# A change to a kernel

A Trainium2 kernel in raw Bass. Each change is traced through the code before it is run; then its result is given, and at the end why.

## The inputs

The reference program's inputs, by name, type and shape:

~~~text
x: float32 [128, 64, 128]
ctx_1024: float32 [128, 64, 128]
mask_BxSxS2_bf1: bool [128, 64, 64]
g_xattn: float32 [4]
g_ffn: float32 [4]
L0_xattn_Wq: float32 [128, 1024]
L0_xattn_Wk: float32 [128, 1024]
L0_xattn_Wv: float32 [128, 1024]
L0_xattn_Wo: float32 [1024, 128]
L0_ffn_W_sw: float32 [128, 8]
L0_ffn_b_sw: float32 [8]
L0_ffn_W1: float32 [8, 128, 512]
L0_ffn_b1: float32 [8, 512]
L0_ffn_W2: float32 [8, 512, 128]
L0_ffn_b2: float32 [8, 128]
L1_xattn_wq: float32 [128, 128]
L1_xattn_bq: float32 [128]
L1_xattn_wk: float32 [128, 128]
L1_xattn_bk: float32 [128]
L1_xattn_wv: float32 [128, 128]
L1_xattn_bv: float32 [128]
L1_xattn_wo: float32 [128, 128]
L1_xattn_bo: float32 [128]
L1_ffn_w1: float32 [512, 128]
L1_ffn_b1: float32 [512]
L1_ffn_w2: float32 [128, 512]
L1_ffn_b2: float32 [128]
L2_xattn_Wq: float32 [128, 128]
L2_xattn_bq: float32 [128]
L2_xattn_Wk: float32 [128, 128]
L2_xattn_bk: float32 [128]
L2_xattn_Wv: float32 [128, 128]
L2_xattn_bv: float32 [128]
L2_xattn_Wo: float32 [128, 128]
L2_xattn_bo: float32 [128]
L2_ffn_router_kernel_DE: float32 [128, 8]
L2_ffn_kernel_gating_EDF: float32 [8, 128, 256]
L2_ffn_kernel_up_EDF: float32 [8, 128, 256]
L2_ffn_kernel_down_EFD: float32 [8, 256, 128]
L3_xattn_Wq: float32 [128, 128]
L3_xattn_bq: float32 [128]
L3_xattn_Wk: float32 [128, 128]
L3_xattn_bk: float32 [128]
L3_xattn_Wv: float32 [128, 128]
L3_xattn_bv: float32 [128]
L3_xattn_Wo: float32 [128, 128]
L3_xattn_bo: float32 [128]
L3_ffn_Wg: float32 [128, 8]
L3_ffn_W1: float32 [8, 128, 512]
L3_ffn_b1: float32 [8, 512]
L3_ffn_W2: float32 [8, 512, 128]
L3_ffn_b2: float32 [8, 128]
~~~

## The kernel

This version passes the check below. Parts that the changes do not touch are left out, as marked.

~~~python
from contextlib import ExitStack
import numpy as np
import concourse.bass as bass
from concourse import mybir
P = 128
ALU = mybir.AluOpType
ACT = mybir.ActivationFunctionType
F32 = mybir.dt.float32
BF16 = mybir.dt.bfloat16
U8 = mybir.dt.uint8
I32 = mybir.dt.int32
U32 = mybir.dt.uint32
AX = mybir.AxisListType
BATCH, SEQ, D = 128, 64, 128
TOKENS = BATCH * SEQ
TILES = TOKENS // P
HEADS = 16
EXPERTS = 8
CAP = TOKENS // EXPERTS
FF = 512
FF2 = 256
SLOTS = 512
SUB = SLOTS // P
SLOT_TILES = TOKENS // SLOTS
REGION = TOKENS + SLOTS
TOP2_TILES = 2 * TOKENS // SLOTS + EXPERTS
PAD_ROWS = TOP2_TILES * SLOTS
BATCH_TILES = 8
LN_EPS = 1e-5
# ... lines 30 to 36 stand in the diff
    c[:, C_IDENT:C_IDENT + P] = np.eye(P)
    c[:, C_TRI:C_TRI + P] = np.triu(np.ones((P, P)))
    c[:, C_ONES:C_ONES + P] = 1.0
    for j in range(4):
        c[:, C_JMASK + j] = (np.arange(P) % 32) // 8 == j
# ... lines 42 to 48 stand in the diff
        self.counts = {}
    def live(self, s):
        return self.i is not None or 0 <= self.t - s < self.items
    def par(self, s, buffers=2):
        return (self.t - s) % buffers
    def item(self, s):
        return self.t - s if self.i is None else self.i * self.unroll + (self.t - s)
    def done(self, s):
        if self.i is None:
            return max(0, min(self.t - s + 1, self.items))
# ... lines 59 to 64 stand in the diff
        return self.eng.to_reg(self.i * (self.unroll // items) + (self.t - s + 1) // items)
    def landed(self, s, dmas=1):
        if self.i is None:
            return 16 * dmas * ((self.t - s) // 2 + 1) if self.t >= s else 0
        return self.eng.to_reg(self.i * (8 * dmas * self.unroll) + 16 * dmas * ((self.t - s) // 2 + 1))
def pipeline(eng, items, depth, emit, unroll=2):
    first = -(-depth // unroll) * unroll
    for t in range(first):
        emit(Step(eng, items, t))
    with eng.Fori(0, (items - first) // unroll) as i:
        for k in range(unroll):
            emit(Step(eng, items, first + k, i, unroll, depth))
    for t in range(items, items + depth - 1):
        emit(Step(eng, items, t))
def wait(eng, sem, count):
    if not (isinstance(count, int) and count <= 0):
        eng.wait_ge(sem, count)
class Phase:
    def __init__(self, nc, ctx, name):
        self.nc, self.ctx, self.name = nc, ctx, name
        self.held = []
        ctx.callback(self.clear)
    def clear(self):
        self.nc.clear_and_free_semaphores(self.held)
        self.nc.all_engine_barrier()
    def sb(self, name, shape, dt=F32):
        return self.ctx.enter_context(self.nc.sbuf_tensor(f"{self.name}_{name}", shape, dt))
    def ps(self, name, shape, dt=F32):
        return self.ctx.enter_context(self.nc.psum_tensor(f"{self.name}_{name}", shape, dt))
    def sem(self, name):
        self.held.append(self.nc.alloc_semaphore(f"{self.name}_{name}"))
        return self.held[-1]
    def sems(self, names):
        return [self.sem(n) for n in names.split()]
def load_inputs(nc, g, t):
    with ExitStack() as ctx:
        ph = Phase(nc, ctx, "setup")
        gates_raw = ph.sb("gates_raw", [P, 8])
        loaded, tanh_done, gates_in = ph.sems("loaded tanh_done gates_in")
        block = ctx.enter_context(nc.Block())
        @block.sync
        def _(sp):
            sp.dma_start(gates_raw[:, 0:4], t["g_xattn"].partition_broadcast(P)).then_inc(gates_in, 16)
            sp.dma_start(gates_raw[:, 4:8], t["g_ffn"].partition_broadcast(P)).then_inc(gates_in, 16)
            sp.dma_start(g.const[:, :], t["consts"]).then_inc(loaded, 16)
            sp.dma_start(g.x[:, :, :], t["x"].rearrange("(t p) d -> p t d", p=P)).then_inc(loaded, 16)
            sp.wait_ge(loaded, 32)
        @block.scalar
        def _(act):
            act.wait_ge(gates_in, 32)
            nc.scalar.activation(g.gate[:, :], gates_raw[:, :], ACT.Tanh).then_inc(tanh_done, 1)
        @block.vector
        def _(dve):
            nc.vector.memset(g.neg_half[:, :], -0.5).then_inc(tanh_done, 1)
            nc.vector.memset(g.eps[:, :], LN_EPS).then_inc(tanh_done, 1)
            dve.wait_ge(loaded, 32)
            nc.vector.tensor_copy(g.const_bf[:, :], g.const[:, 0:384]).then_inc(tanh_done, 1)
class Head:
    def __init__(self, ph, g, rows, ks, own):
        self.g, self.rows, self.ks, self.own = g, rows, ks, own
# ... lines 125 to 128 left out
        self.index_done, self.terms_done, self.combined = ph.sems("index_done terms_done combined")
        self.partly = [ph.sem(f"partly{k}") for k in range(ks + own - 1)]
    def gather(self, nc, pool, t, s, ready, count):
        g, n0, n2 = self.g, t.done(s), t.done(s + 2)
# ... lines 133 to 144 left out
    def combine(self, nc, pool, t, s, ready, count):
        g, n1, n2 = self.g, t.done(s), t.done(s + 1)
        landed = t.landed(s, 2 * self.ks)
        tiles = bass.ds(t.item(s) * 2, 2)
        xs = g.x[:, tiles, :]
# ... lines 150 to 168 left out
        self.g, self.w, self.bias, self.kind, self.slots, self.tiles = g, w, bias, kind, slots, tiles
# ... lines 170 to 173 left out
        self.st, self.mv = ph.sb("tail_st", [P, 2, tiles, 6]), ph.sb("tail_mv", [P, 2, tiles, 2])
        self.var_eps, self.rstd = ph.sb("tail_var_eps", [P, 2, tiles]), ph.sb("tail_rstd", [P, 2, tiles])
        self.prod = ph.sb("products", [P, tiles, EXPERTS, D])
        self.rev, self.base = ph.sb("rev", [P, EXPERTS]), ph.sb("slot_base", [P, EXPERTS])
        self.rest, self.cand = ph.sb("rest", wide), ph.sb("cand", wide)
        self.topv, self.best = ph.sb("topv", narrow), ph.sb("best", narrow)
        self.hot = [ph.sb(f"hot{k}", wide) for k in range(self.ks)]
        self.chosen, self.before, self.of_batch = ph.sb("chosen", wide, BF16), ph.sb("before", [P, EXPERTS], BF16), ph.sb("of_batch", [P, EXPERTS])
# ... lines 182 to 185 left out
        self.rows = ph.sb("rows_out", [P, 2, tiles, D])
# ... lines 187 to 193 left out
        self.ph, self.steps = ph, {}
# ... lines 195 to 220 left out
        g, par, k = self.g, t.par(s), self.tiles
        out = s + 5 + self.nb
        n0, n2, n3 = t.done(s), t.done(s + 2), t.done(s + 3)
# ... lines 224 to 274 left out
    def count(self, nc, pe, t, s, bank):
        tri, ones = self.g.const_bf[:, C_TRI:C_TRI + P], self.g.const_bf[:, C_ONES:C_ONES + P]
        chosen = self.chosen[:, :, :].rearrange("p t e -> p (t e)")
        n = BATCH_TILES * EXPERTS
        nc.tensor.matmul(bank[:, 0:n], tri, chosen, start=True, stop=False)
        for shift in range(EXPERTS, n, EXPERTS):
            nc.tensor.matmul(bank[:, shift:n], ones, chosen[:, 0:n - shift], start=False, stop=False)
        nc.tensor.matmul(bank[:, 0:n], ones, self.before[:, :].unsqueeze(1).broadcast_to([P, BATCH_TILES, EXPERTS]),
                         start=False, stop=True).then_inc(self.counted, 1)
    def read_counts(self, nc, dve, t, s, bank, neighbour=None):
# ... lines 285 to 293 left out
        g, k, V = self.g, self.tiles, nc.vector
        n0, n1, n3 = t.done(s), t.done(s + 1), t.done(s + 3)
# ... lines 296 to 396 left out
def attention_narrow(nc, g, name, gate_col, wq, bq, wk, bk, wv, bv, wo, bo, kind, mask=None, head=None, tail=None):
    ITEMS, TPI = TILES // 2, 2
    SCALE = float(1.0 / np.sqrt(np.float32(8)))
    folded = kind == "masked"
    with ExitStack() as ctx:
        ph = Phase(nc, ctx, name)
        head = head and Head(ph, g, *head)
        tail = tail and Tail(ph, g, *tail, 2)
        wq_s, wk_s, wv_s = ph.sb("wq", [P, D]), ph.sb("wk", [P, D]), ph.sb("wv", [P, 2, 64])
        wo_s = ph.sb("wo", [P, 2, 2, D]) if folded else ph.sb("wo", [P, D])
        bq_s, bk_s = ph.sb("bq", [P, 1]), ph.sb("bk", [P, 1])
        bv_s, bo_s = ph.sb("bv", [P, 64]), ph.sb("bo", [1, D])
        bq_scaled, bk_masked = ph.sb("bq_scaled", [P, 1]), ph.sb("bk_masked", [P, 4])
        ctx_t = ph.sb("ctx_t", [P, 2, 256])
        st, mv = ph.sb("st", [P, 2, TPI, 6]), ph.sb("mv", [P, 2, TPI, 2])
        var_eps, rstd = ph.sb("var_eps", [P, 2, TPI]), ph.sb("rstd", [P, 2, TPI])
        xn, xn_t = ph.sb("xn", [P, 2, TPI, D]), ph.sb("xn_t", [P, 2, 256])
        q_t, k_t = ph.sb("q_t", [P, 2, 256]), ph.sb("k_t", [P, 2, 4, 256])
        val = ph.sb("val", [P, 2, 4, 8, 18])
        prob = ph.sb("prob", [P, 2, 4, TPI, 4, 64])
        top = ph.sb("top", [P, 4, TPI, 4])
        prob_t = ph.sb("prob_t", [P, 16, P])
        recip = ph.sb("recip", [P, TPI, 8, 2])
# ... lines 420 to 423 left out
        S = ph.ps("S", [P, 4, TPI, 4, 64])
        PT = ph.ps("PT", [P, 2, 512])
        A, B = ph.ps("A", [P, 512]), ph.ps("B", [P, 512])
        weights_in, ready = ph.sem("weights_in"), ph.sem("ready")
        ctx_in = [ph.sem(f"ctx_in{k}") for k in range(2)]
# ... lines 429 to 436 left out
        block = ctx.enter_context(nc.Block())
        LOADED = 16 * (9 + (mask is not None) + folded)
        READY = 5 + (mask is not None)
        UNROLL = tail.nb if tail else 2
        DEPTH = 8
        ident = g.const[:, C_IDENT:C_IDENT + P]
# ... lines 443 to 463 left out
            def step(t):
                done_v = t.done(4)
                if t.live(2):
                    wait(sp, v_filled, done_v)
                    sp.dma_start(ctx_t[:, t.par(2), :], g.ctx_t[:, bass.ds(t.item(2) * 256, 256)]).then_inc(
                        ctx_in[t.par(2)], 16)
# ... lines 470 to 477 left out
        def _(pool):
            F = 2 if head else 0
# ... lines 480 to 677 left out
        def _(pe):
            def step(t):
# ... lines 680 to 731 left out
                if ranks_next:
# ... lines 733 to 735 left out
                    bank_read((v_drained, n5), (wo_drained if folded else ot_drained, n7), (counts_read, ranks_before))
                    tail.count(nc, pe, t, 8, A[:, 256:512])
                if t.live(4):
                    pe.wait_ge(ready, READY)
                    wait(pe, xt_drained, n2)
                    bank_read((v_drained, n5), (wo_drained if folded else ot_drained, n7))
# ... lines 742 to 747 left out
                if t.live(7) and not folded:
                    pe.wait_ge(ready, READY)
                    wait(pe, ot_drained, n7)
                    wait(pe, qk_drained, n3)
                    bank_read((o_drained, n6), (wo_drained, n8))
# ... lines 753 to 761 left out
                if t.live(6):
                    pe.wait_ge(ready, READY)
                    wait(pe, o_drained, n6)
                    wait(pe, v_drained, n4)
                    bank_read((xt_drained, n2), (wo_drained if folded else ot_drained, n7), (counts_read, ranks))
# ... lines 767 to 780 left out
                if t.live(5):
                    pe.wait_ge(ready, READY)
                    wait(pe, pt_drained[2], n5)
                    wait(pe, pt_drained[3], n5)
                    wait(pe, v_drained, n5)
                    if folded:
                        wait(pe, qk_drained, n3)
                    else:
                        wait(pe, wo_drained, n7)
                    bank_read((qk_drained, n3), (o_drained, n6))
                    for tile in range(2):
                        for b in range(2):
                            for hp in range(8):
                                col = 144 * tile + 18 * hp
                                last = nc.tensor.matmul(
                                    B[64 * b:64 * b + 64, col:col + 18],
                                    prob_t[:, 4 * (hp // 2) + 2 * tile + hp % 2, 64 * b:64 * b + 64],
# ... lines 798 to 803 stand in the diff
    with ExitStack() as ctx:
        ph = Phase(nc, ctx, "l0")
        tail = Tail(ph, g, *router, 1)
        wq_s, wk_s = ph.sb("wq", [P, 8, P]), ph.sb("wk", [P, 8, P])
        wv_s, wo_s = ph.sb("wv", [P, 2, 512]), ph.sb("wo", [P, 8, D])
        ctx_t = ph.sb("ctx_t", [P, 2, P])
        st, mv = ph.sb("st", [P, 2, 6]), ph.sb("mv", [P, 2, 2])
        var_eps, rstd = ph.sb("var_eps", [P, 2]), ph.sb("rstd", [P, 2])
        xn, xn_t = ph.sb("xn", [P, 2, D]), ph.sb("xn_t", [P, 2, P])
        q_t, k_t = ph.sb("q_t", [P, 2, 8, P]), ph.sb("k_t", [P, 2, 8, P])
        val = ph.sb("val", [P, 2, 2, 8, 64])
        prob = ph.sb("prob", [P, 2, 8, 2, 64])
        top, total, recip = ph.sb("top", [P, 2, 8]), ph.sb("total", [P, 2, 8, 2]), ph.sb("recip", [P, 8, 2])
        prob_t = ph.sb("prob_t", [P, 8, P])
        ctx_out, ctx_out_t = ph.sb("ctx_out", [P, 8, 2, 64]), ph.sb("ctx_out_t", [P, 8, P])
        S, O = ph.ps("S", [P, 2, 8, 64]), ph.ps("O", [P, 2, 8, 64])
# ... lines 820 to 823 left out
        weights_in, ready, zeroed, rows_zeroed, first_zeroed = ph.sems("weights_in ready zeroed rows_zeroed first_zeroed")
        UNROLL = tail.nb
        tail.slots_clear = (first_zeroed, 16 * DEPTH)
        ctx_in = [ph.sem(f"ctx_in{k}") for k in range(2)]
        (stats_part, stats_done, eps_done, rstd_done, xn_done, s_filled, s_drained, top_done, prob_ready,
         total_done, o_filled, recip_done, o_drained) = ph.sems(
            "stats_part stats_done eps_done rstd_done xn_done s_filled s_drained top_done prob_ready "
            "total_done o_filled recip_done o_drained")
        BANKS = [[("q0", 3), ("v0", 4), ("pt1", 5)], [("q1", 3), ("v1", 4), ("wo", 7)],
                 [("k0", 3), ("xt", 2), ("ot0", 6)], [("k1", 3), ("pt0", 5), ("ot1", 6)]]
        filled = {n: ph.sem(n + "_filled") for uses in BANKS for n, _ in uses}
        drained = {n: ph.sem(n + "_drained") for uses in BANKS for n, _ in uses}
        where = {n: b for b, uses in enumerate(BANKS) for n, _ in uses}
        ident = g.const[:, C_IDENT:C_IDENT + P]
        block = ctx.enter_context(nc.Block())
        @block.sync
        def _(sp):
            sp.dma_start(wq_s[:, :, :], t_in["L0_wq"].rearrange("d (c n) -> d c n", c=8)).then_inc(weights_in, 16)
            sp.dma_start(wk_s[:, :, :], t_in["L0_wk"].rearrange("d (c n) -> d c n", c=8)).then_inc(weights_in, 16)
            sp.dma_start(wv_s[:, :, :], t_in["L0_wv"]).then_inc(weights_in, 16)
            sp.dma_start(wo_s[:, :, :], t_in["L0_wo"].rearrange("(c p) d -> p c d", p=P)).then_inc(weights_in, 16)
            tail.load(sp)
            sp.wait_ge(zeroed, 1)
            def step(t):
                values = t.done(4)
                if t.live(2):
                    wait(sp, filled["v1"], values)
                    sp.dma_start(ctx_t[:, t.par(2), :], g.ctx_t[:, bass.ds(t.item(2) * P, P)]).then_inc(ctx_in[t.par(2)], 16)
                if t.i is None and t.t < DEPTH:
                    sp.dma_start(first_v[t.t], zeros[:, :]).then_inc(first_zeroed, 16)
                if t.live(0):
                    sp.dma_start(slots_v[bass.ds(t.item(0), 1)].rearrange("n p a -> (n p) a"), zeros[:, 0:slots_v.shape[2]]).then_inc(
                        rows_zeroed, 16)
            pipeline(sp, ITEMS, DEPTH, step)
            sp.wait_ge(rows_zeroed, 16 * ITEMS)
        @block.gpsimd
        def _(pool):
            def step(t):
                n0 = t.done(0)
                if t.live(0):
                    pool.wait_ge(ready, 1)
                    wait(pool, stats_done, n0)
                    nc.gpsimd.tensor_tensor(var_eps[:, t.par(0):t.par(0) + 1], mv[:, t.par(0), 1:2], g.eps[:, 0:1],
                                            ALU.add).then_inc(eps_done, 1)
                    pool.wait_ge(ready, 1)
                    wait(pool, eps_done, n0)
                    nc.gpsimd.tensor_tensor(rstd[:, t.par(0):t.par(0) + 1], var_eps[:, t.par(0):t.par(0) + 1],
                                            g.neg_half[:, 0:1], ALU.pow).then_inc(rstd_done, 1)
                tail.pool(nc, pool, t, 8)
            pipeline(pool, ITEMS, 8 + tail.depth(), step, UNROLL)
            tail.finish(pool, ITEMS)
        @block.vector
        def _(dve):
# ... lines 877 to 880 left out
            def step(t):
                n0, n1, n2, n3, n4, n5, n6, n7 = (t.done(s) for s in range(8))
# ... lines 883 to 923 left out
                    nc.vector.scalar_tensor_tensor(xs, R[:, where["wo"], 0:D].unsqueeze(1), g.gate[:, 0:1], xs,
                                                   ALU.mult, ALU.add).then_inc(drained["wo"], 1)
# ... lines 926 to 1067 left out
        ph = Phase(nc, ctx, name)
# ... lines 1069 to 1076 left out
        expert, row, used = ph.sb("expert", [P, TOP2_TILES]), ph.sb("row", [P, TOP2_TILES]), ph.sb("used", [P, TOP2_TILES])
        end_row = ph.sb("end_row", [P, E], I32)
        TOT = ph.ps("TOT", [P, E])
        shifted, soft_ready, diff_ready, diff_exp, chained, counted, ends_known, rows_zeroed = ph.sems(
            "shifted soft_ready diff_ready diff_exp chained counted ends_known rows_zeroed")
        block = ctx.enter_context(nc.Block())
        V = nc.vector
        @block.sync
        def _(sp):
            if ks == 2:
                sp.wait_ge(ends_known, 1)
                for e in range(E):
                    end = sp.value_load(end_row[0:1, e:e + 1], min_val=PAD_ROWS, max_val=PAD_ROWS + E * REGION - SLOTS)
                    sp.dma_start(g.slots[bass.ds(end, SLOTS)].rearrange("(p s) d -> p s d", s=SUB), zero_rows[:, :, :]).then_inc(
                        rows_zeroed, 16)
                sp.wait_ge(rows_zeroed, 16 * E)
# ... lines 1093 to 1174 left out
        def _(act):
            if kind == "first":
                return
            act.wait_ge(shifted, 1)
            nc.scalar.activation(soft[:, :, :], soft[:, :, :], ACT.Exp).then_inc(soft_ready, 1)
            if ks == 2:
                act.wait_ge(shifted, 2)
                nc.scalar.activation(second[:, :], second[:, :], ACT.Exp).then_inc(soft_ready, 1)
                act.wait_ge(diff_ready, 1)
                nc.scalar.activation(second[:, :], second[:, :], ACT.Exp).then_inc(diff_exp, 1)
        @block.tensor
        def _(pe):
            if ks == 2:
                ones = g.const_bf[:, C_ONES:C_ONES + P]
                nc.tensor.matmul(TOT[:, :], ones, g.total_by_row[:, :], start=True, stop=True).then_inc(counted, 1)
# ... lines 1190 to 1193 left out
        ph = Phase(nc, ctx, "combine")
# ... lines 1195 to 1197 left out
        block = ctx.enter_context(nc.Block())
# ... lines 1199 to 1202 left out
        def _(pool):
            for n in range(GROUPS):
                if n >= 4:
                    pool.wait_ge(term_done, n - 3)
                for tile in range(n * GROUP, n * GROUP + GROUP):
                    pool.indirect_dma_start(got[:, n % 4, tile % GROUP, :], None, rows,
                                            bass.IndirectOffsetOnAxis(ap=g.get[0][:, tile:tile + 1], axis=0),
                                            bounds_check=rows.shape[0] - 1, oob_is_err=False).then_inc(arrived[n % 4], 16)
        @block.vector
        def _(dve):
            for n in range(GROUPS):
                dve.wait_ge(arrived[n % 4], 16 * GROUP * (n // 4 + 1))
                if n >= 2:
                    dve.wait_ge(added, n - 1)
                nc.vector.tensor_tensor(term[:, n % 2, :, :], got[:, n % 4, :, :],
                                        g.weight[0][:, tiles(n)].unsqueeze(2).broadcast_to([P, GROUP, D]), ALU.mult).then_inc(term_done, 1)
                dve.wait_ge(term_done, n + 1)
                nc.vector.tensor_tensor(g.x[:, tiles(n), :], g.x[:, tiles(n), :], term[:, n % 2, :, :], ALU.add).then_inc(added, 1)
        @block.sync
        def _(sp):
            for n in range(GROUPS):
                sp.wait_ge(added, n + 1)
                sp.dma_start(out_v[:, tiles(n), :], g.x[:, tiles(n), :]).then_inc(stored, 16)
            sp.wait_ge(stored, 16 * GROUPS)
def experts(nc, g, name, slots, rows, w1, b1, w2, b2, kind):
    dynamic = kind == "silu"
    ITEMS = TOP2_TILES if dynamic else SLOT_TILES
    DEPTH = 5
    FC = 2 if dynamic else 4
    C = ERF_C if kind == "gelu" else 1.0
    with ExitStack() as ctx:
        ph = Phase(nc, ctx, name)
        xs = ph.sb("xs", [P, 2, SUB, D])
# ... lines 1236 to 1241 left out
        X, Y, H = ph.ps("X", [P, 512]), ph.ps("Y", [P, 512]), ph.ps("H", [P, 4, 512])
# ... lines 1243 to 1248 left out
        block = ctx.enter_context(nc.Block())
# ... lines 1250 to 1382 left out
def bitlinear_ffn(nc, g, t_in):
    ITEMS, DEPTH, UNROLL = TILES // 2, 11, 4
    gate_col = 5
    with ExitStack() as ctx:
        ph = Phase(nc, ctx, "bit")
# ... lines 1388 to 1393 left out
        st, mv = ph.sb("st", [P, 2, 2, 6]), ph.sb("mv", [P, 2, 2, 2])
        var_eps, rstd = ph.sb("var_eps", [P, 2, 2]), ph.sb("rstd", [P, 2, 2])
        xn, hid = ph.sb("xn", [P, 4, 2, D]), ph.sb("hid", [P, 4, 2, FF])
        ssq, big = ph.sb("ssq", [P, 2, 4, 2]), ph.sb("big", [P, 2, 4, 2])
        root, unit, inv = ph.sb("root", [P, 2, 2]), ph.sb("unit", [P, 2, 2]), ph.sb("inv", [P, 2, 2])
        mult, deq = ph.sb("mult", [P, 2, 4, 2]), ph.sb("deq", [P, 2, 4, 2])
# ... lines 1400 to 1404 left out
        XT, H = ph.ps("XT", [P, 1024], BF16), ph.ps("H", [P, 2, FF])
        HT, Y, W = ph.ps("HT", [P, 8, P], BF16), ph.ps("Y", [P, 512]), ph.ps("W", [P, 512])
# ... lines 1407 to 1412 left out
        block = ctx.enter_context(nc.Block())
        V = nc.vector
        @block.sync
        def _(sp):
            sp.dma_start(w_raw[0][:, :], t_in["B_w1"]).then_inc(weights_in, 16)
            sp.dma_start(w_raw[1][:, :].rearrange("p (c d) -> p c d", c=4), t_in["B_w2"].rearrange("(c p) d -> p c d", p=P)).then_inc(
                weights_in, 16)
            sp.dma_start(b1_s[:, :], t_in["B_b1"].partition_broadcast(P)).then_inc(weights_in, 16)
            sp.dma_start(b2_s[:, :], t_in["B_b2"].partition_broadcast(P)).then_inc(weights_in, 16)
# ... lines 1422 to 1556 left out
        def _(act):
            def step(t):
# ... lines 1559 to 1571 left out
                if t.live(3):
# ... lines 1573 to 1575 left out
                    for k in range(2):
                        last = nc.scalar.activation(x_round[:, k, :], xn[:, t.par(3, 4), k, :], ACT.Identity, bias=magic[:, :],
                                                    scale=mult[:, 0, t.par(3, 4), k:k + 1])
# ... lines 1579 to 1591 left out
                if t.live(8):
# ... lines 1593 to 1595 left out
                    for k in range(2):
                        last = nc.scalar.activation(h_round[:, k, :], hid[:, t.par(8, 4), k, :], ACT.Identity, bias=magic[:, :],
                                                    scale=mult[:, 1, t.par(8, 4), k:k + 1])
# ... lines 1599 to 1601 left out
        def _(pe):
            pe.wait_ge(w_summed, 1)
            nc.tensor.matmul(W[:, 0:2], g.const[:, C_ONES:C_ONES + P], w_sum[:, :], start=True, stop=True).then_inc(w_totalled, 1)
            ident = g.const_bf[:, C_IDENT:C_IDENT + P]
            def step(t):
                n4, n5, n6, n9, n10, n11 = (t.done(s) for s in (4, 5, 6, 9, 10, 11))
                if t.live(4):
                    pe.wait_ge(ready, 1)
                    wait(pe, xq_done, n4)
                    wait(pe, xt_drained, n5)
# ... lines 1612 to 1614 left out
                if t.live(5):
                    pe.wait_ge(ready, 1)
                    wait(pe, xt_drained, n5)
                    wait(pe, h_read, n6)
# ... lines 1619 to 1639 left out
def build(nc, t, out):
    with ExitStack() as ctx:
        g = G()
        g.x = ctx.enter_context(nc.sbuf_tensor("x_stream", [P, TILES, D], F32))
        g.const = ctx.enter_context(nc.sbuf_tensor("const_table", [P, C_COLS], F32))
        g.const_bf = ctx.enter_context(nc.sbuf_tensor("const_bf", [P, 384], BF16))
        g.gate = ctx.enter_context(nc.sbuf_tensor("gates", [P, 8], F32))
        g.neg_half = ctx.enter_context(nc.sbuf_tensor("neg_half", [P, 8], F32))
        g.eps = ctx.enter_context(nc.sbuf_tensor("eps", [P, 8], F32))
        g.ctx_t = t["ctx_t"]
        g.slots = nc.dram_tensor("slots", [PAD_ROWS + EXPERTS * REGION, D], F32).ap()
        load_inputs(nc, g, t)
        def sb(name, shape, dt=F32):
            return ctx.enter_context(nc.sbuf_tensor(name, shape, dt))
        g.xn, g.logits = sb("xn_all", [P, TILES, D]), sb("logits", [P, TILES, EXPERTS])
        g.get = [sb(f"get{k}", [P, TILES], U32) for k in range(2)]
        g.weight = [sb(f"weight{k}", [P, TILES]) for k in range(2)]
        g.put = [sb(f"put{k}", [P, TILES], U32) for k in range(2)]
        g.keep, g.put_row = sb("keep", [P, TILES]), [sb(f"put_row{k}", [P, TILES]) for k in range(2)]
        g.tile_expert, g.tile_row = sb("tile_expert", [P, TOP2_TILES], I32), sb("tile_row", [P, TOP2_TILES], I32)
        g.total_by_row = sb("total_by_row", [P, EXPERTS], BF16)
        def moe(n, slots, kind, act_kind, col):
            rows = nc.dram_tensor(f"rows{n}", [PAD_ROWS if kind == "top2" else TOKENS, D], F32).ap()
            weigh(nc, g, f"weigh{n}", kind, col)
            experts(nc, g, f"experts{n}", slots, rows, t[f"F{n}_w1"], t.get(f"F{n}_b1"), t[f"F{n}_w2"], t.get(f"F{n}_b2"), act_kind)
            return rows
# ... lines 1666 to 1673 stand in the diff
        rows2 = moe(2, g.slots, "top2", "silu", 6)
        attention_narrow(nc, g, "l3", 3, t["L3_wq"], t["L3_bq"], t["L3_wk"], t["L3_bk"], t["L3_wv"], t["L3_bv"],
                         t["L3_wo"], t["L3_bo"], "stable", head=(rows2, 2, False), tail=(t["F3_wg"], None, "gated", first_rows))
        rows3 = moe(3, first_rows, "gated", "relu", 7)
# ... lines 1678 to 1684 stand in the diff
        return r.transpose(0, 2, 1, 3).reshape(w.shape[0], 2, -1)
    for n, p, tr in (("L1", "L1_xattn_w", True), ("L2", "L2_xattn_W", False), ("L3", "L3_xattn_W", True)):
        for m in "qkvo":
            w = a[p + m]
# ... lines 1689 to 1695 stand in the diff
    o["F3_wg"], o["F2_wg"] = a["L3_ffn_Wg"].T, a["L2_ffn_router_kernel_DE"].T
    for n in (0, 3):
        for m in ("W1", "b1", "W2", "b2"):
            o[f"F{n}_{m.lower()}"] = a[f"L{n}_ffn_{m}"]
        o[f"F{n}_b1"] = o[f"F{n}_b1"].reshape(EXPERTS, 4, P).transpose(0, 2, 1)
    o["F2_w1"] = np.concatenate([a["L2_ffn_kernel_gating_EDF"], a["L2_ffn_kernel_up_EDF"]], axis=2)
    o["F2_w2"] = a["L2_ffn_kernel_down_EFD"]
    o["B_w1"], o["B_w2"] = a["L1_ffn_w1"].T, a["L1_ffn_w2"].T
    o["B_b1"], o["B_b2"] = a["L1_ffn_b1"], a["L1_ffn_b2"]
    o["L2_wo"] = a["L2_xattn_Wo"].reshape(2, 64, D).transpose(1, 0, 2)
    return {k: np.ascontiguousarray(v) for k, v in o.items()}
def kernel(**inputs):
    import numpy as _np
    import concourse.bacc as _bacc
# ... lines 1710 to 1719 left out
~~~

## The check

Each version is built for the chip and then run in the instruction-level simulator with its race detector on. The run must end, and the outputs must be finite and agree with the reference within bounds. A version can fail by a data race, a semaphore race, a deadlock, NaN or inf, wrong values, a read of memory that it has not written, or a refusal by the build. The simulator fills memory that was never written with NaN and refuses most reads of bytes that still belong to an earlier tile. The race detector takes semaphore waits and drains, with what follows from them, as order. Queue order serves between TensorE's matmuls and transposes, except in the row-tile case below; on another engine it does not order a compute instruction's write after an earlier compute instruction's read, whatever the distance. It also counts as data races, when nothing orders them, two engines on one PSUM bank and 32-partition quadrant, reads included; two matmuls from different row tiles of one tiling mode into one bank and quadrant; and two Pool instructions in which different Q7 cores both read or both write the same 16 partitions, the cores being counted from each operand's start partition. A wait on an engine's compute instruction covers its earlier compute instructions. Most reads of SBUF or PSUM bytes last written under another tensor's name are refused, padding included.

## Change 1, to the kernel above

~~~diff
--- before.py
+++ after.py
@@ -30,7 +30,7 @@
 ERF_C = float(np.sqrt(2.0) / 1.41421)
 MAGIC = 1.5 * 2.0 ** 23
 BIG = 3.0e38
-C_IDENT, C_TRI, C_ONES, C_JMASK, C_ECOL, C_BLK, C_ITEM = 0, 128, 256, 384, 388, 396, 412
+C_IDENT, C_TRI, C_ONES, C_JMASK, C_ECOL, C_BLK, C_SUMS, C_ITEM = 0, 128, 256, 384, 388, 396, 412, 476
 C_COLS = C_ITEM + TOP2_TILES
 def constants():
     c = np.zeros((P, C_COLS), np.float32)
@@ -42,7 +42,14 @@
     c[:, C_ECOL:C_ECOL + EXPERTS] = np.arange(EXPERTS)
     c[:, C_BLK:C_BLK + 16] = np.arange(16) * SLOTS
     c[:, C_ITEM:] = np.arange(TOP2_TILES)
+    for a in range(2):
+        for h in range(2):
+            c[64 * h:64 * h + 64, C_SUMS + 32 * a + 8 * (2 * a + h):C_SUMS + 32 * a + 8 * (2 * a + h) + 8] = 1.0
     return c
+def top_selector():
+    row, col = np.arange(P)[:, None] % 32, np.arange(512)[None, :]
+    split, tile, j = row // 8, row % 8 // 4, row % 4
+    return -((split < 3) & (tile == col // 256) & (j == col % 256 // 64)).astype(np.float32)
 class Step:
     def __init__(self, eng, items, t, i=None, unroll=2, depth=None):
         self.eng, self.items, self.t, self.i, self.unroll, self.depth = eng, items, t, i, unroll, depth
@@ -59,6 +66,10 @@
         if s not in self.counts:
             self.counts[s] = self.eng.to_reg(self.i * self.unroll + (self.t - s + 1))
         return self.counts[s]
+    def count(self, s):
+        if self.i is None:
+            return max(0, self.t - s + 1)
+        return self.eng.to_reg(self.i * self.unroll + (self.t - s + 1))
     def batches(self, s, items):
         if self.i is None:
             return max(0, min(self.t - s + 1, self.items)) // items
@@ -798,6 +809,303 @@
                                     val[:, t.par(5), 2 * tile + b, hp, :], start=True, stop=True)
                     last.then_inc(o_filled, 1)
             pipeline(pe, ITEMS, DEPTH + 5 if tail else DEPTH, step, UNROLL)
+def attention_transposed(nc, g, name, gate_col, wq, bq, wk, bk, wv, bv, wo, bo, sel_in, head):
+    ITEMS, DEPTH, UNROLL = TILES // 2, 8, 4
+    SCALE = float(1.0 / np.sqrt(np.float32(8)))
+    with ExitStack() as ctx:
+        ph = Phase(nc, ctx, name)
+        head = Head(ph, g, *head)
+        wq_s, wk_s, wv_s, wo_s = ph.sb("wq", [P, D]), ph.sb("wk", [P, D]), ph.sb("wv", [P, 2, 64]), ph.sb("wo", [P, D])
+        bq_s, bk_s, bv_s, bo_s = ph.sb("bq", [P, 1]), ph.sb("bk", [P, 1]), ph.sb("bv", [P, 1]), ph.sb("bo", [1, D])
+        bq_scaled, bk_masked, bv_three = ph.sb("bq_scaled", [P, 1]), ph.sb("bk_masked", [P, 4]), ph.sb("bv_three", [P, 3])
+        bias, bias_rest = ph.sb("bias", [3, D]), ph.sb("bias_rest", [3, D])
+        bias_part, bias_rows = ph.sb("bias_part", [3, 3, D], BF16), ph.sb("bias_rows", [3, D], BF16)
+        sel_raw, sel = ph.sb("sel_raw", [P, 512]), ph.sb("sel", [P, 4, P], BF16)
+        ctx_t = ph.sb("ctx_t", [P, 4, 256])
+        st, mv = ph.sb("st", [P, 2, 2, 6]), ph.sb("mv", [P, 2, 2, 2])
+        var_eps, rstd = ph.sb("var_eps", [P, 2, 2]), ph.sb("rstd", [P, 2, 2])
+        xn, xn_t = ph.sb("xn", [P, 2, 2, D]), ph.sb("xn_t", [P, 2, 256])
+        q_t, k_m = ph.sb("q_t", [P, 4, 256]), ph.sb("k_m", [P, 4, 4, 4, 64])
+        val = ph.sb("val", [P, 2, 4, 4, 8, 8])
+        top, rest = ph.sb("top", [P, 4, 8]), ph.sb("rest", [P, 4, 8])
+        split, top_t = ph.sb("split", [P, 4, 4, 8], BF16), ph.sb("top_t", [P, P], BF16)
+        prob_t = ph.sb("prob_t", [P, 2, 4, 2, 2, P])
+        recip, out_t = ph.sb("recip", [P, 256]), ph.sb("out_t", [P, 2, 256])
+        X = ph.ps("X", [P, 4, 512])
+        A, B, C, W = ph.ps("A", [P, 512]), ph.ps("B", [P, 512]), ph.ps("C", [P, 512]), ph.ps("W", [P, 512])
+        (weights_in, ready, cleared, chained, bias_filled, stats_part, stats_done, eps_done, rstd_done, xn_done, a_filled, a_drained, qk_filled, qk_drained,
+         s_filled, top_done, hi_done, rest_done, mid_done, split_done, st_filled, prob_ready,
+         o_filled, recip_done, o_drained, w_filled, w_drained) = ph.sems(
+            "weights_in ready cleared chained bias_filled stats_part stats_done eps_done rstd_done xn_done a_filled a_drained qk_filled qk_drained "
+            "s_filled top_done hi_done rest_done mid_done split_done st_filled prob_ready "
+            "o_filled recip_done o_drained w_filled w_drained")
+        ctx_in = [ph.sem(f"ctx_in{k}") for k in range(4)]
+        block = ctx.enter_context(nc.Block())
+        ident = g.const[:, C_IDENT:C_IDENT + P]
+        LOADED, READY = 16 * 9, 1
+        def ctx_landed(t, s):
+            if t.i is None:
+                return 16 * ((t.t - s) // 4 + 1) if t.t >= s else 0
+            return t.eng.to_reg(t.i * 16 + 16 * ((t.t - s) // 4 + 1))
+        @block.sync
+        def _(sp):
+            sp.dma_start(wq_s[:, :], wq).then_inc(weights_in, 16)
+            sp.dma_start(wk_s[:, :], wk).then_inc(weights_in, 16)
+            sp.dma_start(wv_s[:, :, :], wv).then_inc(weights_in, 16)
+            sp.dma_start(wo_s[:, :], wo).then_inc(weights_in, 16)
+            sp.dma_start(bq_s[:, :], bq).then_inc(weights_in, 16)
+            sp.dma_start(bk_s[:, :], bk).then_inc(weights_in, 16)
+            sp.dma_start(bv_s[:, :], bv).then_inc(weights_in, 16)
+            sp.dma_start(bo_s[:, :], bo).then_inc(weights_in, 16)
+            sp.dma_start(sel_raw[:, :], sel_in).then_inc(weights_in, 16)
+            def step(t):
+                if t.live(1):
+                    wait(sp, a_filled, t.count(2))
+                    sp.dma_start(ctx_t[:, t.par(1, 4), :], g.ctx_t[:, bass.ds(t.item(1) * 256, 256)]).then_inc(
+                        ctx_in[t.par(1, 4)], 16)
+            pipeline(sp, ITEMS, DEPTH, step, UNROLL)
+        @block.gpsimd
+        def _(pool):
+            def step(t):
+                if t.live(0):
+                    head.gather(nc, pool, t, 0, ready, READY)
+                if t.live(1):
+                    head.combine(nc, pool, t, 1, ready, READY)
+                if t.live(2):
+                    pool.wait_ge(ready, READY)
+                    wait(pool, stats_done, t.done(2))
+                    nc.gpsimd.tensor_tensor(var_eps[:, t.par(2), :], mv[:, t.par(2), :, 1], g.eps[:, 0:2], ALU.add).then_inc(eps_done, 1)
+                    pool.wait_ge(ready, READY)
+                    wait(pool, eps_done, t.done(2))
+                    nc.gpsimd.tensor_tensor(rstd[:, t.par(2), :], var_eps[:, t.par(2), :], g.neg_half[:, 0:2], ALU.pow).then_inc(rstd_done, 1)
+            pipeline(pool, ITEMS, 3, step, UNROLL)
+        @block.vector
+        def _(dve):
+            V = nc.vector
+            V.memset(val[:, :, :, :, :, :], 0.0).then_inc(cleared, 1)
+            V.memset(split[:, :, :, :], 0.0).then_inc(cleared, 1)
+            dve.wait_ge(weights_in, LOADED)
+            V.tensor_scalar(bq_scaled[:, :], bq_s[:, :], SCALE, None, ALU.mult)
+            V.tensor_tensor(bk_masked[:, :], g.const[:, C_JMASK:C_JMASK + 4], bk_s[:, :].broadcast_to([P, 4]), ALU.mult)
+            V.tensor_copy(bv_three[:, :], bv_s[:, :].broadcast_to([P, 3])).then_inc(chained, 1)
+            V.tensor_copy(sel[:, :, :], sel_raw[:, :].rearrange("p (a n) -> p a n", a=4))
+            dve.wait_ge(bias_filled, 1)
+            V.tensor_copy(bias[:, :], W[0:3, 0:D]).then_inc(chained, 1)
+            dve.wait_ge(chained, 2)
+            V.tensor_copy(bias_part[:, 0, :], bias[:, :]).then_inc(chained, 1)
+            dve.wait_ge(chained, 3)
+            V.tensor_tensor(bias_rest[:, :], bias[:, :], bias_part[:, 0, :], ALU.subtract).then_inc(chained, 1)
+            dve.wait_ge(chained, 4)
+            V.tensor_copy(bias_part[:, 1, :], bias_rest[:, :]).then_inc(chained, 1)
+            dve.wait_ge(chained, 5)
+            V.tensor_tensor(bias_part[:, 2, :], bias_rest[:, :], bias_part[:, 1, :], ALU.subtract).then_inc(chained, 1)
+            dve.wait_ge(chained, 6)
+            V.tensor_scalar(bias[:, :], bias_part[:, 0, :], g.const[0:3, C_IDENT:C_IDENT + 1], None, ALU.mult).then_inc(chained, 1)
+            dve.wait_ge(chained, 7)
+            V.scalar_tensor_tensor(bias_rest[:, :], bias_part[:, 1, :], g.const[0:3, C_IDENT + 1:C_IDENT + 2], bias[:, :],
+                                   ALU.mult, ALU.add).then_inc(chained, 1)
+            dve.wait_ge(chained, 8)
+            V.scalar_tensor_tensor(bias_rows[:, :], bias_part[:, 2, :], g.const[0:3, C_IDENT + 2:C_IDENT + 3], bias_rest[:, :],
+                                   ALU.mult, ALU.add).then_inc(chained, 1)
+            dve.wait_ge(chained, 9)
+            dve.wait_ge(cleared, 2)
+            V.memset(recip[:, 0:1], 0.0).then_inc(ready, 1)
+            def step(t):
+                n0, n1, n3, n4, n5, n6, n7 = (t.done(s) for s in (0, 1, 3, 4, 5, 6, 7))
+                if t.live(4):
+                    dve.wait_ge(ready, READY)
+                    wait(dve, s_filled, n4)
+                    V.tensor_reduce(top[:, :, :].rearrange("p r a -> p (r a)"), X[:, :, :].rearrange("p r (a k) -> p (r a) k", k=64),
+                                    AX.X, ALU.max).then_inc(top_done, 1)
+                if t.live(0):
+                    dve.wait_ge(ready, READY)
+                    wait(dve, head.combined, n0)
+                    for tile in range(2):
+                        last = V.bn_stats(st[:, t.par(0), tile, :], g.x[:, bass.ds(t.item(0) * 2 + tile, 1), :])
+                    last.then_inc(stats_part, 1)
+                if t.live(4):
+                    dve.wait_ge(ready, READY)
+                    wait(dve, top_done, n4)
+                    wait(dve, w_filled, t.count(5))
+                    V.tensor_copy(split[:, :, 0, :], top[:, :, :]).then_inc(hi_done, 1)
+                if t.live(0):
+                    dve.wait_ge(ready, READY)
+                    wait(dve, stats_part, n0)
+                    for tile in range(2):
+                        last = V.bn_aggr(mv[:, t.par(0), tile, :], st[:, t.par(0), tile, :])
+                    last.then_inc(stats_done, 1)
+                if t.live(4):
+                    dve.wait_ge(ready, READY)
+                    wait(dve, hi_done, n4)
+                    V.tensor_tensor(rest[:, :, :], top[:, :, :], split[:, :, 0, :], ALU.subtract).then_inc(rest_done, 1)
+                if t.live(4):
+                    dve.wait_ge(ready, READY)
+                    wait(dve, rest_done, n4)
+                    V.tensor_copy(split[:, :, 1, :], rest[:, :, :]).then_inc(mid_done, 1)
+                if t.live(1):
+                    dve.wait_ge(ready, READY)
+                    wait(dve, rstd_done, n1)
+                    wait(dve, a_filled, n3)
+                    for tile in range(2):
+                        last = V.tensor_scalar(
+                            xn[:, t.par(1), tile, :].unsqueeze(1), g.x[:, bass.ds(t.item(1) * 2 + tile, 1), :],
+                            mv[:, t.par(1), tile, 0:1], rstd[:, t.par(1), tile:tile + 1], ALU.subtract, ALU.mult)
+                    last.then_inc(xn_done, 1)
+                if t.live(4):
+                    dve.wait_ge(ready, READY)
+                    wait(dve, mid_done, n4)
+                    V.tensor_tensor(split[:, :, 2, :], rest[:, :, :], split[:, :, 1, :], ALU.subtract).then_inc(split_done, 1)
+                if t.live(6):
+                    dve.wait_ge(ready, READY)
+                    wait(dve, o_filled, n6)
+                    V.reciprocal(recip[:, :], C[:, 256:512]).then_inc(recip_done, 1)
+                    dve.wait_ge(ready, READY)
+                    wait(dve, recip_done, n6)
+                    V.tensor_tensor(out_t[:, t.par(6), :], C[:, 0:256], recip[:, :], ALU.mult).then_inc(o_drained, 1)
+                if t.live(4) or t.live(7):
+                    dve.wait_ge(ready, READY)
+                    wait(dve, w_filled, t.count(4))
+                    if t.live(4):
+                        last = V.tensor_copy(top_t[:, :], W[:, 256:384])
+                    if t.live(7):
+                        xs = g.x[:, bass.ds(t.item(7) * 2, 2), :]
+                        last = V.scalar_tensor_tensor(xs, W[:, 0:256].rearrange("p (t d) -> p t d", t=2),
+                                                      g.gate[:, gate_col:gate_col + 1], xs, ALU.mult, ALU.add)
+                    last.then_inc(w_drained, 1)
+            pipeline(dve, ITEMS, DEPTH, step, UNROLL)
+        @block.scalar
+        def _(act):
+            def step(t):
+                n3, n5 = t.done(3), t.done(5)
+                if t.live(3):
+                    act.wait_ge(ready, READY)
+                    wait(act, qk_filled, n3)
+                    for j in range(4):
+                        nc.scalar.activation(k_m[:, t.par(3, 4), :, j, :], B[:, 256:512].rearrange("p (b k) -> p b k", b=4), ACT.Identity,
+                                             bias=bk_masked[:, j:j + 1], scale=g.const[:, C_JMASK + j:C_JMASK + j + 1])
+                    nc.scalar.activation(q_t[:, t.par(3, 4), :], B[:, 0:256], ACT.Identity, bias=bq_scaled[:, :],
+                                         scale=SCALE).then_inc(qk_drained, 1)
+                if t.live(2) or t.live(5):
+                    act.wait_ge(ready, READY)
+                    wait(act, a_filled, t.count(2))
+                    if t.live(2):
+                        last = nc.scalar.copy(xn_t[:, t.par(2), :], A[:, 0:256])
+                    if t.live(5):
+                        for h in range(2):
+                            rows = slice(64 * h, 64 * h + 64)
+                            last = nc.scalar.copy(val[rows, t.par(5), :, :, h::6, :].rearrange("p b r a c -> p (b r) a c"),
+                                                  A[rows, 256:512].rearrange("p (b a c) -> p b a c", a=2, c=8))
+                    last.then_inc(a_drained, 1)
+                if t.live(5):
+                    act.wait_ge(ready, READY)
+                    wait(act, st_filled, n5)
+                    nc.scalar.activation(prob_t[:, t.par(5), :, :, :, :].rearrange("p r t a q -> p (r t a q)"),
+                                         X[:, :, :].rearrange("p r n -> p (r n)"), ACT.Exp).then_inc(prob_ready, 1)
+            pipeline(act, ITEMS, DEPTH, step, UNROLL)
+        @block.tensor
+        def _(pe):
+            pe.wait_ge(weights_in, LOADED)
+            pe.wait_ge(chained, 1)
+            nc.tensor.matmul(W[0:3, 0:D], bv_three[:, :], wo_s[:, :], start=True, stop=False)
+            nc.tensor.matmul(W[0:3, 0:D], g.const[0:1, C_ONES:C_ONES + 3], bo_s[:, :], start=False, stop=True).then_inc(bias_filled, 1)
+            def step(t):
+                n2, n3, n4, n5, n6, n7 = (t.done(s) for s in range(2, 8))
+                if t.live(4):
+                    pe.wait_ge(ready, READY)
+                    wait(pe, qk_drained, n4)
+                    wait(pe, prob_ready, t.done(6))
+                    for tile in range(2):
+                        for r in range(4):
+                            for b in range(2):
+                                rows = slice(32 * r, 32 * r + 32)
+                                seq = slice(128 * tile + 64 * b, 128 * tile + 64 * b + 64)
+                                last = nc.tensor.matmul(
+                                    X[64 * b:64 * b + 64, r, 256 * tile:256 * tile + 256], q_t[rows, t.par(4, 4), seq],
+                                    k_m[rows, t.par(4, 4), 2 * tile + b, :, :].rearrange("p j k -> p (j k)"), start=True, stop=True)
+                    last.then_inc(s_filled, 1)
+                if t.live(3):
+                    pe.wait_ge(ready, READY)
+                    wait(pe, a_drained, n3)
+                    wait(pe, ctx_in[t.par(3, 4)], ctx_landed(t, 3))
+                    wait(pe, qk_drained, n4)
+                    nc.tensor.matmul(B[:, 256:512], wk_s[:, :], ctx_t[:, t.par(3, 4), :], start=True, stop=True)
+                    nc.tensor.matmul(B[:, 0:256], wq_s[:, :], xn_t[:, t.par(3), :], start=True, stop=True).then_inc(qk_filled, 1)
+                if t.live(2) or t.live(5):
+                    pe.wait_ge(ready, READY)
+                    wait(pe, a_drained, t.count(3))
+                    if t.live(2):
+                        wait(pe, xn_done, n2)
+                        for tile in range(2):
+                            last = nc.tensor.transpose(A[:, P * tile:P * tile + P], xn[:, t.par(2), tile, :], ident)
+                    if t.live(5):
+                        for b in range(4):
+                            for h in range(2):
+                                last = nc.tensor.matmul(A[64 * h:64 * h + 64, 256 + 64 * b:256 + 64 * b + 64],
+                                                        ctx_t[:, t.par(5, 4), 64 * b:64 * b + 64], wv_s[:, h, :],
+                                                        start=True, stop=True)
+                    last.then_inc(a_filled, 1)
+                if t.live(5):
+                    pe.wait_ge(ready, READY)
+                    wait(pe, top_done, t.done(4))
+                    wait(pe, w_drained, t.count(5))
+                    if not t.live(4):
+                        wait(pe, prob_ready, t.done(6))
+                    for tile in range(2):
+                        for a in range(2):
+                            for r in range(4):
+                                rows = slice(32 * r, 32 * r + 32)
+                                col = 256 * tile + 128 * a
+                                nc.tensor.matmul(X[:, r, col:col + 128], sel[rows, 2 * tile + a, :], top_t[rows, :],
+                                                 start=tile == 0 and a == 0, stop=False)
+                    for tile in range(2):
+                        for a in range(2):
+                            for b in range(2):
+                                for r in range(4):
+                                    rows = slice(32 * r, 32 * r + 32)
+                                    col = 256 * tile + 128 * a + 64 * b
+                                    last = nc.tensor.matmul(
+                                        X[:, r, col:col + 64],
+                                        k_m[rows, t.par(5, 4), 2 * tile + b, 2 * a:2 * a + 2, :].rearrange("p j k -> p (j k)"),
+                                        q_t[rows, t.par(5, 4), 128 * tile + 64 * b:128 * tile + 64 * b + 64],
+                                        start=False, stop=(tile, a, b) == (1, 1, 1))
+                    last.then_inc(st_filled, 1)
+                if t.live(6):
+                    pe.wait_ge(ready, READY)
+                    wait(pe, prob_ready, n6)
+                    wait(pe, a_drained, t.count(3))
+                    wait(pe, o_drained, n7)
+                    for tile in range(2):
+                        for b in range(2):
+                            for a in range(2):
+                                for r in range(4):
+                                    col = 128 * tile + 64 * b
+                                    nc.tensor.matmul(
+                                        C[32 * r:32 * r + 32, col:col + 64],
+                                        val[:, t.par(6), 2 * tile + b, r, 4 * a:4 * a + 4, :].rearrange("p j c -> p (j c)"),
+                                        prob_t[:, t.par(6), r, tile, a, 64 * b:64 * b + 64], start=a == 0, stop=a == 1)
+                        for a in range(2):
+                            for r in range(4):
+                                col = 256 + 128 * tile
+                                last = nc.tensor.matmul(
+                                    C[32 * r:32 * r + 32, col:col + 128], g.const[:, C_SUMS + 32 * a:C_SUMS + 32 * a + 32],
+                                    prob_t[:, t.par(6), r, tile, a, :], start=a == 0, stop=a == 1)
+                    last.then_inc(o_filled, 1)
+                if t.live(4) or t.live(7):
+                    pe.wait_ge(ready, READY)
+                    wait(pe, w_drained, t.count(5))
+                    if t.live(4):
+                        wait(pe, split_done, n4)
+                        last = nc.tensor.matmul(W[:, 256:384], split[:, :, :, :].rearrange("p r s a -> p (r s a)"),
+                                                g.const_bf[:, C_IDENT:C_IDENT + P], start=True, stop=True)
+                    if t.live(7):
+                        wait(pe, o_drained, n7)
+                        nc.tensor.matmul(W[:, 0:256], g.const_bf[0:3, C_ONES:C_ONES + P],
+                                         bias_rows[:, :].unsqueeze(1).broadcast_to([3, 2, D]), start=True, stop=False)
+                        for tile in range(2):
+                            last = nc.tensor.matmul(W[:, P * tile:P * tile + P], out_t[:, t.par(7), P * tile:P * tile + P], wo_s[:, :],
+                                                    start=False, stop=tile == 1)
+                    last.then_inc(w_filled, 1)
+            pipeline(pe, ITEMS, DEPTH, step, UNROLL)
 def attention_wide(nc, g, t_in, router):
     ITEMS, DEPTH = TILES, 8
     SCALE = 1.0 / 8.0
@@ -1666,8 +1974,8 @@
         first_rows = g.slots[0:TOKENS]
         attention_wide(nc, g, t, (t["F0_wg"], t["F0_bg"], "first", first_rows))
         rows0 = moe(0, first_rows, "first", "gelu", 4)
-        attention_narrow(nc, g, "l1", 1, t["L1_wq"], t["L1_bq"], t["L1_wk"], t["L1_bk"], t["L1_wv"], t["L1_bv"],
-                         t["L1_wo"], t["L1_bo"], "softmax", head=(rows0, 1, True))
+        attention_transposed(nc, g, "l1", 1, t["L1_wq"], t["L1_bq"], t["L1_wk"], t["L1_bk"], t["L1_wv"], t["L1_bv"],
+                             t["L1_wo"], t["L1_bo"], t["top_sel"], head=(rows0, 1, True))
         bitlinear_ffn(nc, g, t)
         attention_narrow(nc, g, "l2", 2, t["L2_wq"], t["L2_bq"], t["L2_wk"], t["L2_bk"], t["L2_wv"], t["L2_bv"],
                          t["L2_wo"], t["L2_bo"], "masked", t["mask"], tail=(t["F2_wg"], None, "top2", g.slots))
@@ -1678,7 +1986,7 @@
         combine_and_store(nc, g, rows3, out)
 def lay_out(a):
     o = {"x": a["x"].reshape(TOKENS, D), "ctx_t": a["ctx_1024"].reshape(TOKENS, D).T,
-         "g_xattn": a["g_xattn"], "g_ffn": a["g_ffn"], "consts": constants()}
+         "g_xattn": a["g_xattn"], "g_ffn": a["g_ffn"], "consts": constants(), "top_sel": top_selector()}
     o["mask"] = a["mask_BxSxS2_bf1"].view(np.uint8).reshape(TILES, P, SEQ).transpose(1, 0, 2)
     def halves(w):
         r = w.reshape(w.shape[0], 8, 2, -1)
@@ -1689,7 +1997,7 @@
             w = w.T if tr else w
             o[f"{n}_w{m}"] = halves(w) if m == "v" else w
             b = a[f"{n}_xattn_b{m}"]
-            o[f"{n}_b{m}"] = {"v": halves(b[None])[0], "o": b[None]}.get(m, b[:, None])
+            o[f"{n}_b{m}"] = {"v": b[:, None] if n == "L1" else halves(b[None])[0], "o": b[None]}.get(m, b[:, None])
     o["L0_wq"], o["L0_wk"], o["L0_wo"] = a["L0_xattn_Wq"], a["L0_xattn_Wk"], a["L0_xattn_Wo"]
     o["L0_wv"] = halves(a["L0_xattn_Wv"])
     o["F0_wg"], o["F0_bg"] = a["L0_ffn_W_sw"].T, a["L0_ffn_b_sw"]
~~~

### Trace

1. Hunks in order.
- Constants: C_SUMS at 412 to 475, C_ITEM moved to 476, C_COLS 516; `top_selector` builds a [128, 512] table of 0 and -1.
- `Step.count`: an uncapped step count.
- `attention_transposed`: PSUM X (4 banks), A, B, C, W (1 each), new SBUF tensors, 27 semaphores plus `ctx_in` x4, five queues.
- `build`: l1 uses the new function.
- `lay_out`: `top_sel` added, L1 bv becomes [128, 1].

2. Space. X+A+B+C+W = 8 banks, exactly PSUM. SBUF: prob_t 16 KiB, k_m 16, val 8, ctx_t 4, q_t 4, the rest near 15. With x_stream and xn_all at 32 KiB each and small tables, that is about 135 KiB plus Head's buffers, whose sizes are left out. The limit is about 208 KiB.

3. Head order. wv via `halves`: column = (hp, c) for parity h, head = 2hp+h. A[64h.., 256:512] splits as (b r) a c, so hp = 2r+a and head = 4r+2a+h. val slot `h::6` gives h and h+6, that is 4a+(2a+h). Slice `4*a:4*a+4` puts it at row 32r+8j+c with j = 2a+h: natural feature order, which wo and the unpermuted bv expect. Other slots hold the memset zero.

4. Scores. S: X[64b+q, r, 256tile+64j+k]; the reduce gives top[r, 4tile+j]. split is (r, s, a), so top_t row = 32r+8s+4tile+j. `top_selector` tests row%8//4 == tile, row%4 == j, s < 3, with col = 256tile+64j+k: it matches. k_m slice 2a:2a+2 gives partition 64h+k of head 2a+h, and the subtraction uses the same j. Three bf16 parts carry the fp32 maximum, so exp sees at most about 0. C_SUMS block 32a+8(2a+h) on rows 64h sums the same head. C columns 0:256 and 256:512 agree in (tile, b, q).

5. Does accumulation survive? X: start only at tile 0, a 0, clearing all four quadrants of bank r. Later columns then find clear bits and overwrite, and the k_m matmuls add. C: between a=0 and a=1 of one r only other quadrants are touched, with M=32. W: columns 256:384 are complete before the start at 0:256, which clears bits and not data; out_t then adds. The Trainium skill's PSUM page gives exactly this rule.

6. Do row tiles share a bank? Row group r writes only `X[..., r, ...]`, bank r, in both S and transposed S. C, A and B use K=128. W mixes K=1 or 3 with K=128, which are different tiling modes rather than two row tiles of one mode.

7. Preamble. chained 1 covers bv_three; PE fills W[0:3], bias_filled 1; chained 2 to 9 each follow the writer they need. `bias` is rewritten after chained 6, `bias_rest` after 7, both after their readers. Identity columns pick part k on row k, so ones(3) sums the three parts. `ready` comes last, after `cleared` 2, so the zeroed val and split and the tables sel and bk_masked are complete before any step.

8. Loop limits. ITEMS 32, first 8, loop (32-8)/4 = 6 trips, tail t=32..38. Pool: first 4, 7 trips, tail 32..33. ctx_landed adds 16 per trip per buffer, one item in four: it agrees.

9. A counts. The block runs at steps 2..36, so a_filled after step t is t-1 = count(2), the ACT wait. PE waits a_drained count(3) = t-2, step t-1. At t=37 stage 6 wants 35; steps 2..36 supply 35.

10. W counts. Steps 4..35 and 7..38 join into 4..38; w_filled after t is t-3 = count(4). PE's count(5) = t-4 is step t-1. At t=38: 35 and 34, both reached. top_t is rewritten only after w_filled of step t, which follows the PE's stage 5 read.

11. X, the shared buffer. In a middle step, S(t-4) waits prob_ready t-5 (exp of item t-6). DVE reads, stage 5 waits top_done t-3, writes S^T(t-5), ACT reads. At t=5, can S of item 1 overwrite item 0 before DVE reads it? Stage 5 was absent at t=4 and prob_ready's count is 0. But at t=4 the PE's last block has `wait(pe, split_done, n4)`, count 1, and DVE reaches that past `wait(dve, top_done, n4)`. The read is ordered. At t=36 stage 4 is absent, and `if not t.live(4)` waits prob_ready 31.

12. ctx_t. SP at step t loads item t-1 over item t-5, last read by PE stage 5 of step t; `wait(sp, a_filled, t.count(2))` covers that step. PE needs item t-1 only at step t+2. Each `ctx_in` has one DMA in flight.

13. ACT outputs. q_t and k_m item t-3 overwrite t-7, read at PE step t-2; qk_filled of step t covers it. val and prob_t item t-5 overwrite t-7, read at step t-1; a_filled and st_filled of step t cover. xn_t item t-2 overwrites t-4, read at t-1: covered by a_filled. B: PE waits qk_drained n4.

14. DVE and Pool reuse.
- split: hi copy waits w_filled count(5), after split_done of step t-1, covering DVE's own reads of top and rest.
- top: s_filled follows the same PE wait.
- mv: bn_aggr item t follows the xn read at t-1; the stats_part wait covers it.
- st: rstd_done at step t-1 implies the earlier bn_aggr finished.
- xn: a_filled n3 = t-2, PE step t-1.
- recip: the next o_filled needs o_drained. out_t: o_filled of step t covers step t-1's W read.
- rstd: stats_done of item p follows the xn of item p-2.

15. Can the queues lock? PE step t waits on ACT and DVE of t-1, plus top_done and split_done of DVE step t. Before these DVE needs only PE's s_filled of step t, work of step t-1, and Pool's combined item t and rstd of t-1. Pool step t+1 supplies both, waiting for stats_done of t-1. ACT step t follows PE step t in PE's own order. No cycle. Head's inner waits are left out; its printed calls use done and landed, and landed adds 32 per DMA per trip for two buffers at unroll 4, which is right.

16. Operands. bf16 pairs with bf16 (sel/top_t, split/identity, ones/bias_rows) and fp32 with fp32. Each two-tensor DVE operation has at most one PSUM input, and its SBUF inputs start at partition 0. Pool touches no PSUM. Every output fits a bank; start partitions are 0, 32, 64 or 96.

17. Weighing. No fault is found. The riskiest access is S of item 1 into X at t=5, closed by `wait(pe, split_done, n4)` at t=4. Left over are Head's unprinted lines and how `top_sel` is declared in `kernel`. The forecast is a pass.

Verdict before the run: it passes the check (chance of passing: 86 in 100).

### Result

The version passed the check. It also gave the right result on a Trainium2 chip.

## Why change 1 passed

A near version failed with a data race:

~~~text
PsumBankConflict: PSUM bank conflict (core 0): PE WRITE(l1_X) and the earlier Activation READ(l1_X) both use PSUM bank 0, partitions 0-31, and nothing orders them: the earlier instruction is Activation instruction #926 and engine PE is only synchronized with Activation instructions through #925.
Prior Instruction I-9186 : ACT Activation wait:S[l1_st_filled]>=31 out=[dt.float32@l1_prob_t_set:[[4096, 128], [1, 2048]]] in=[dt.float32@l1_X_set:[[2048, 128], [1, 2048]], 0, 1, 0] func=ActivationFunctionType.Exp  update:S[l1_prob_ready]++1
[cut]
~~~

From that version to this one:

~~~diff
--- before.py
+++ after.py
@@ -1049,4 +1049,6 @@
                     wait(pe, top_done, t.done(4))
                     wait(pe, w_drained, t.count(5))
+                    if not t.live(4):
+                        wait(pe, prob_ready, t.done(6))
                     for tile in range(2):
                         for a in range(2):
~~~

X holds one item's scores at a time. At each PE step, stage 5 writes item t-5 into the banks that ACT's Exp of item t-6 read. While stage 4 is live, its block has `wait(pe, prob_ready, t.done(6))` before its matmuls, and the stage 5 writes inherit that wait.

At t=36 stage 4 would be item 32 and is absent. Stage 5 still writes item 31, so the wait must come from `if not t.live(4): wait(pe, prob_ready, t.done(6))`, which is 31 there: the Exp of item 30.

The near version lacks exactly these two lines. Its message names an ACT Exp with `wait:S[l1_st_filled]>=31`, which is item 30, against a PE write to `l1_X`, bank 0.

The last ACT completion PE then holds is a_drained at `t.count(3)` = 34. Those are ACT's copies at step 35, issued just before that Exp; they are likely #925, with the Exp as #926. `top_done` and `w_drained` are DVE work. They do not wait for this Exp.

The rule comes from the message and the check, and the Trainium skill's PSUM page agrees: two engines on one bank and quadrant need ordering.

The trace in hindsight. Step 11 decided it. It found that stage 4 is absent at t=36 and that the guarded wait needs prob_ready 31, and both recount correctly. Step 17 nevertheless named S of item 1 at t=5 as the riskiest access. That access is ordered by `wait(pe, split_done, n4)` at t=4, but the near version broke at the tail.

Steps 2 and 15 left Head's unprinted lines open, and step 17 added the declaration of `top_sel`. The pass settles these for the simulator. The correct chip result supports the output there, but does not by itself prove every ordering.

To carry over. When a later pipeline stage relies on a wait made in an earlier stage's conditional block, check the first drain step where the earlier stage is no longer live. Unless other waits or drains already order it there, the later stage needs its own wait on the last reader of the shared PSUM bank.
